# A change to a kernel

A Trainium2 kernel in raw Bass. Each change is traced through the code before it is run; then its result is given, and at the end why.

## The inputs

From the reference program:

~~~python
kernel_name = 'mk_adj_preln_d4_adj_r2_f03cf6'
~~~

The reference program's inputs, by name, type and shape:

~~~text
x: float32 [4096, 128]
adj: float32 [4096, 4096]
L0_gnn_W: float32 [128, 128]
L0_gnn_b: float32 [128]
L1_gnn_W: float32 [128, 128]
L1_gnn_b: float32 [128]
L2_gnn_weight: float32 [128, 128]
L2_gnn_a_l: float32 [128]
L2_gnn_a_r: float32 [128]
L2_gnn_b: float32 [128]
L3_gnn_gat_W: float32 [3, 128, 128]
L3_gnn_gat_a: float32 [3, 256, 1]
L3_gnn_edge_Wih: float32 [384, 128]
L3_gnn_edge_Whh: float32 [384, 128]
L3_gnn_edge_bih: float32 [384]
L3_gnn_edge_bhh: float32 [384]
L3_gnn_node_Wih: float32 [384, 128]
L3_gnn_node_Whh: float32 [384, 128]
L3_gnn_node_bih: float32 [384]
L3_gnn_node_bhh: float32 [384]
~~~

## The kernel

This version passes the check below. Parts that the changes do not touch are left out, as marked.

~~~python
import itertools
import math
from contextlib import ExitStack
import concourse.bass as bass
from concourse import mybir
from concourse.alu_op_type import AluOpType as ALU
ACT = mybir.ActivationFunctionType
AX = mybir.AxisListType
F32 = mybir.dt.float32
F32R = mybir.dt.float32r
BF16 = mybir.dt.bfloat16
I32 = mybir.dt.int32
FP8 = mybir.dt.float8e4
P = 128
N = 4096
T = N // P
W = 512
C = N // W
Q = W // P
G = T // Q
UNIT = Q * W
HEADS = 3
EPS = 1e-5
# ... lines 24 to 34 left out
SCORES = 2 * HEADS
# ... lines 36 to 41 stand in the diff
AHEAD = 2
EARLY = T - 2 * Q
PLACES = 3
MARGIN = 20.0
# ... lines 46 to 53 stand in the diff
NORM_STEPS, NORM_SUMS, NORM_EXP = 19, 3, 16
PREP_HEAD, PREP_PARTS, PREP_STEPS, PREP_ACT = 9, 2, 10, 8
SLOW_STEPS = 1
CELL_A, CELL_STEPS = 3, 6
def at(c, step, off, size):
    if isinstance(c, int):
        return slice(step * c + off, step * c + off + size)
    return bass.ds(c * step + off, size)
class Steps:
    def __init__(self, eng, sem, k, c):
        self.eng, self.sem, self.k, self.base, self.n = eng, sem, k, c * k, 0
    def inc(self, instruction):
        self.n += 1
        instruction.then_inc(self.sem, 1)
    def link(self, instruction):
        self.inc(instruction)
# ... lines 70 to 79 stand in the diff
            return ctx.enter_context(nc.sbuf_tensor(name, shape, dt))
        def sem(name):
            return ctx.enter_context(nc.semaphore(name))
# ... lines 83 to 85 left out
        bank = [ctx.enter_context(nc.psum_tensor(f"bank{i}", [P, W], F32)) for i in range(8)]
        a_lo = shared("a_lo", [P, G * UNIT], F32R)
        ring = sb("ring", [P, G * UNIT])
        x = sb("x", [P, N])
        s_hi = shared("s_hi", [P, N], F32R)
        reg1 = sb("reg1", [P, N])
        s_lo = shared("s_lo", [P, N], F32R)
        reg2 = sb("reg2", [P, N])
        h_hi = shared("h_hi", [P, N], F32R)
        reg3 = sb("reg3", [P, N + T])
        h_lo = shared("h_lo", [P, N], F32R)
        reg4 = sb("reg4", [P, N + W])
        a_hi = shared("a_hi", [P, 8192], F32R)
        work = sb("work", [P, 8192])
        outT = sb("outT", [P, W])
        hn = sb("hn", [P, W])
        hT = sb("hT", [P, W])
        wts = sb("wts", [P, 10 * P])
        gru = sb("gru", [P, 4 * 3 * P])
        cols = sb("cols", [P, 21])
        diag = sb("diag", [P, T])
        ident = sb("ident", [P, P])
        ident_r = sb("ident_r", [P, P], F32R)
        ones = sb("ones", [P, P])
# ... lines 110 to 114 left out
        b2all = sb("b2all", [P, P])
        wel = sb("wel", [P, P])
        wlr = sb("wlr", [P, 2])
        wa = sb("wa", [P, SCORES])
        gb = sb("gb", [P, 8])
        dinv0 = sb("dinv0", [P, T])
        dinv1 = sb("dinv1", [P, T])
# ... lines 122 to 124 left out
        bnst = sb("bnst", [P, C * 6])
        bnmv = sb("bnmv", [P, 6])
        elr = sb("elr", [P, 2 * T])
# ... lines 128 to 143 left out
        w0t, w1t, w2, w2t = (wts[:, i * P:(i + 1) * P] for i in range(4))
# ... lines 145 to 149 left out
        rows = reg4[0:1, 0:2 * P]
        degp = reg4[:, 512:512 + 2 * T]
        deg = reg4[:, 1024:1024 + 7 * T]
# ... lines 153 to 158 stand in the diff
        def gat_acc(c, i):
            b = (0, 5)[c % 2] + i // 2
            return bank[b][:, (i % 2) * 256:(i % 2) * 256 + P + 1]
        SP = 7680
# ... lines 163 to 165 left out
        def plus_minus(region, b):
            both = region[:, b * (UNIT // 2):(b + 1) * (UNIT // 2)]
# ... lines 168 to 173 left out
        SPLIT = (Q - WHOLE) * W
        def edge_hi(n):
            first = (MASKS - 1) * UNIT // 2 + (n % HIGHS) * SPLIT
# ... lines 177 to 181 left out
        VT = T * HEADS * WINDOWS
# ... lines 183 to 194 left out
        THREE = HEADS * W
# ... lines 196 to 213 left out
        LAST = HEADS - 1
# ... lines 215 to 219 left out
        def tile_high(n):
            first = THREE + cut_index(n) % PLACES * W
            return s_lo[:, first:first + W]
        def cell_state(p, c):
# ... lines 224 to 231 stand in the diff
        NODE = ("deg", "agg0", "agg1", "gat")
        s_ln, s_root, s_hturn, s_hT, s_proj, s_pkeep = (
            {p: sem(f"{p}_{what}") for p in NODE}
            for what in ("norm_steps", "norm_root", "h_turned", "hT_kept", "projected", "projection_kept"))
        s_pkeep_act = sem("agg1_projection_kept_act")
        s_scale = {p: sem(f"{p}_scale_steps") for p in ("agg0", "agg1")}
# ... lines 238 to 247 stand in the diff
        s_gmax, s_grelu, s_gexp, s_gy = sem("gat_max"), sem("gat_relu"), sem("gat_exp"), sem("gat_weights")
        s_gmm = s_mm["gat"]
        s_hkept = sem("gat_h_kept")
        s_fix = {p: sem(f"{p}_diagonal_cleared") for p in ("edge", "out")}
# ... lines 252 to 270 left out
        s_src, s_gm, s_ga, s_gv, s_ct, s_res = ({p: sem(f"{p}_{what}") for p in ("edge", "out")}
                                                for what in ("cell_source", "gates_multiplied", "gates_tanh",
                                                             "gates_steps", "cell_turned", "result"))
# ... lines 274 to 281 stand in the diff
                arrival[p, n] = landed[n % SLOTS[p]]
        def mask_load(n):
            if n < MLOADS:
# ... lines 285 to 290 stand in the diff
        def ring_at(p, g, off=0, size=UNIT, c=0):
            slot = (c * G + g) % SLOTS[p]
# ... lines 293 to 298 left out
        PARTS = ("edge", "out")
        def guards_loaded(c):
            return s_guards[c % 2], 16 * (c // 2 + 1)
# ... lines 302 to 326 stand in the diff
            def store_masks(n):
                sp.wait_ge(s_made, n + 1)
                sp.dma_start(masks_d[n * P:(n + 1) * P, :], made[n % MASKS][2]).then_inc(s_stored[n % MASKS], 16)
            def load_masks(n):
                b, _ = mask_load(n)
                if n < MASKS:
                    sp.wait_ge(s_mm["edge"], C * G)
                elif n < MLOADS + MASKS:
                    sp.wait_ge(s_mm["norm"], n - MASKS + 1)
                elif n < 2 * MLOADS:
                    sp.wait_ge(s_ct["edge"], C)
# ... lines 338 to 344 stand in the diff
                load("edge", n)
# ... lines 346 to 355 left out
            def spread(first_row, c, dst):
                return sp.dma_start(dst.rearrange("p (k i) -> p k i", k=HEADS),
                                    lines_d[first_row:first_row + HEADS, c * W:(c + 1) * W].unsqueeze(0)
                                    .to_broadcast([P, HEADS, W]))
# ... lines 360 to 401 left out
        def _(pool):
# ... lines 403 to 416 left out
        def _(act):
            def root(p, c):
                act.wait_ge(s_ln[p], c * LN_STEPS[p] + LN_ROOT[p])
                if p == "gat":
                    act.activation(rstd[:, Q:2 * Q], rstd[:, 0:Q], ACT.Ln).then_inc(s_log, 1)
                    act.wait_ge(s_log, c + 1)
# ... lines 423 to 458 stand in the diff
                tiles_ = slice(first, end)
# ... lines 460 to 476 stand in the diff
                    for g in range(G):
                        if c > 1 and g == 1:
                            finish_hT(p, c - 1)
                        if c > 1 and g == 4:
                            project_keep(p, c - 2)
                        if c > 0 and g == 3:
# ... lines 483 to 508 stand in the diff
                act.activation(reg2[:, at(c, W, -W, W)], bank[3][:, :], ACT.Copy).then_inc(s_hT["gat"], 1)
            def keep_h(c):
                act.wait_ge(s_ln["gat"], c * LN_STEPS["gat"])
                act.activation(reg1[:, at(c, W, -W, W)], hn[:, :], ACT.Relu).then_inc(s_hkept, 1)
# ... lines 513 to 711 left out
        def _(dve):
            def spread(ap, n, axis=2):
# ... lines 714 to 720 stand in the diff
                dve.memset(wconst[:, WINDOWS + b:WINDOWS + b + 1], float(WINDOWS - b))
            dve.wait_ge(s_pc, 3)
            dve.tensor_scalar(offdiag[:, :], ident[:, :], -1.0, 1.0, ALU.mult, ALU.add)
# ... lines 724 to 747 stand in the diff
                for q in range(Q):
                    last = dve.bn_stats(stats[:, q * 6:(q + 1) * 6], x[:, at(c, W, q * P, P)])
                s.link(last)
                hold(dve)
                for q in range(Q):
# ... lines 753 to 806 stand in the diff
                s.done()
            def bn_norm(g):
                if g:
                    dve.wait_ge(s_bnturn, g)
# ... lines 811 to 817 stand in the diff
                    last = dve.scalar_tensor_tensor(xq, bank[2][:, q * P:(q + 1) * P], dinv[:, at(c, Q, q - Q, 1)],
                                                    xq, ALU.mult, ALU.add)
# ... lines 820 to 852 stand in the diff
                            agg_project(p, c - 1)
                        if c > 0 and g == 6:
                            dve.wait_ge(s_hturn[p], c - 1)
                            s.inc(norm_out(s, p, c - 1, c))
                            s.done()
                        dve.wait_ge(s_ahi[p], n + 1)
# ... lines 859 to 872 stand in the diff
# ... lines 873 to 875 left out
            def gat_nodes_in(c, s):
                e = el02[:, at(c, Q, -Q, Q)]
                dve.wait_ge(s_mm["gat"], c * G)
# ... lines 879 to 886 left out
                for q in range(Q):
                    xq = x[:, at(c, W, q * P - W, P)]
# ... lines 889 to 902 left out
                s = Steps(dve, s_pkeep["gat"], U_STEPS, c - 1)
# ... lines 904 to 938 left out
                s = Steps(dve, s_ln["gat"], LN_STEPS["gat"], c - 1)
# ... lines 940 to 942 left out
                        sa = Steps(dve, s_ln["agg1"], LN_STEPS["agg1"], C - 1)
# ... lines 944 to 1048 left out
            s = Steps(dve, s_ln["gat"], LN_STEPS["gat"], C - 1)
# ... lines 1050 to 1056 left out
                    s = Steps(dve, s_gv["edge"], CELL_STEPS, c - 2)
# ... lines 1058 to 1074 left out
            s = Steps(dve, s_gv["edge"], CELL_STEPS, C - 2)
# ... lines 1076 to 1134 left out
            s = Steps(dve, s_gv["edge"], CELL_STEPS, C - 1)
# ... lines 1136 to 1261 left out
        def _(pe):
            def turn(dst, src, m=P):
# ... lines 1264 to 1272 stand in the diff
                                 start=True, stop=True)
# ... lines 1274 to 1282 stand in the diff
                    pe.wait_ge(s_hkept, c)
                    src = reg1[:, at(c, W, -W, W)]
# ... lines 1285 to 1302 stand in the diff
                    pe.wait_ge(s_pkeep_act, c - 1)
                    pe.matmul(bank[5][:, :], wel[:, :], hT[:, :], start=True, stop=True)
                    for q in range(Q):
                        pe.matmul(bank[6][:, 2 * q:2 * q + 2], hT[:, q * P:(q + 1) * P], wlr[:, :],
                                  start=True, stop=True)
                    for q in range(Q):
                        last = pe.matmul(bank[4][:, q * P:(q + 1) * P], hT[:, q * P:(q + 1) * P], w2,
                                         start=True, stop=True)
                else:
                    pe.wait_ge(s_pkeep_act, C)
                    pe.wait_ge(s_pkeep[p], (c - 1) * U_STEPS)
                    for q in range(Q):
# ... lines 1315 to 1329 stand in the diff
                    if c > 1:
                        pe.wait_ge(s_ne, (c - 2) * NORM_STEPS + NORM_SUMS)
                else:
                    pe.wait_ge(s_ln[p], (c - 1) * LN_STEPS[p])
                hold(pe)
                turn(bank[0 if p == "norm" and c == C else 2], outT, m).then_inc(s_turn[p], 1)
            def own_rows(acc, c):
                for q in range(Q):
                    t = c * Q + q
# ... lines 1339 to 1351 stand in the diff
                    for g in range(G):
# ... lines 1353 to 1364 stand in the diff
                        if c == 0 and g == 7 or c > 0 and g == 2:
# ... lines 1366 to 1375 left out
                        last.then_inc(s_mm[p], 1)
# ... lines 1377 to 1380 left out
                        if c > 0 and g == 5:
# ... lines 1382 to 1390 stand in the diff
                elif c == 1:
                    pe.wait_ge(s_pkeep_act, C)
                    pe.wait_ge(s_pkeep["agg1"], C)
                else:
                    pe.wait_ge(s_sum["agg1"], C)
                for g in range(G):
# ... lines 1397 to 1413 left out
                    if c > 1 and g == 4:
# ... lines 1415 to 1420 stand in the diff
                if g == 0:
                    if c > 1:
                        pe.wait_ge(s_sum["edge"], c - 1)
                        pe.wait_ge(s_src["edge"], c - 1)
                    elif c == 1:
                        pe.wait_ge(s_hT["gat"], C)
# ... lines 1427 to 1439 left out
                    part, tile = ring_at("edge", g, q * W, W, c=c), slice(t * P, (t + 1) * P)
# ... lines 1441 to 1636 left out
~~~

## The check

Each version is built for the chip and then run in the instruction-level simulator with its race detector on. The run must end, and the outputs must be finite and agree with the reference within bounds. A version can fail by a data race, a semaphore race, a deadlock, NaN or inf, wrong values, a read of memory that it has not written, or a refusal by the build. The simulator fills memory that was never written with NaN and refuses most reads of bytes that still belong to an earlier tile.

## Change 1, to the kernel above

~~~diff
--- before.py
+++ after.py
@@ -36,6 +36,9 @@
 RING_EDGE = 6
 RING_OUT = 4
 MASKS = 4
+UNIT_SLOTS = 6
+ROW_SLOTS = 5
+HALVES = 2 * T
 MLOADS = 8
 HIGHS = 3
 TILES = 7
@@ -46,8 +49,10 @@
 GBUFS = 3
 WINDOW_MIN = 2.3e-19
 ROUND = 12582912.0
-LN_STEPS = {"deg": 5, "agg0": 6, "agg1": 6, "gat": 10}
-LN_ROOT = {"deg": 3, "agg0": 4, "agg1": 4, "gat": 9}
+DEG_STEPS, DEG_ROOT = 5, 3
+LN_FIRST = 4
+LN_STEPS = {"agg0": 6, "agg1": 6, "gat": 10}
+LN_ROOT = {"agg0": 4, "agg1": 4, "gat": 9}
 GAT_TAKEN = 5
 U_STEPS = 7
 EDGE_STEPS = 4
@@ -70,10 +75,6 @@
         self.eng.wait_ge(self.sem, self.base + self.n)
     def done(self):
         assert self.n == self.k, (self.sem, self.n)
-def over_chunks(eng, body):
-    body(0, True)
-    with eng.Fori(1, C) as c:
-        body(c, False)
 def build(nc, x_d, rows_d, cols_d, diag_d, w_d, gru_d, col_d, row_d, masks_d, lines_d, xs_d, hs_d, out_d):
     with ExitStack() as ctx:
         def sb(name, shape, dt=F32):
@@ -153,6 +154,11 @@
         def gunit(g):
             b = g % GBUFS
             return work[:, b * UNIT:(b + 1) * UNIT]
+        first_stats, first_mv = reg4[:, 2048:2048 + 6 * T], reg4[:, 2304:2304 + 2 * T]
+        first_rstd, b0all = reg4[:, 2432:2432 + 3 * T], reg4[:, 2560:2560 + P]
+        first_hT = [hT[:, :], hn[:, :], outT[:, :]]
+        def layer_hn(c):
+            return (hn, outT)[c % 2]
         xw = reg3[:, :].rearrange("p (t f) -> p t f", f=P + 1)
         def by_dve(n):
             return 2 if n % 2 else 1
@@ -224,8 +230,10 @@
             return reg2[:, at(c, W, -W, W)] if p == "edge" else h_chunk
         s_passed = sem("waits_passed")
         s_const, s_xin = sem("constants_loaded"), sem("x_loaded")
-        s_rows = [sem(f"row_tile_loaded{i}") for i in range(4)]
+        s_rows = [sem(f"row_half_loaded{i}") for i in range(G)]
+        s_gru = sem("cell_weights_loaded")
         s_unit = [sem(f"unit_loaded{i}") for i in range(G)]
+        s_gb = sem("gate_biases")
         s_pc, s_dc, s_pw, s_dw = sem("pool_constants"), sem("dve_constants"), sem("weights_made"), sem("weights_kept")
         s_degd, s_dega, s_degs = sem("degree_half_dve"), sem("degree_half_act"), sem("degree_steps")
         s_degr = sem("degree_root")
@@ -238,10 +246,10 @@
         s_log = sem("gat_norm_log")
         s_bnstat = sem("bn_statistics")
         s_bn, s_bnroot, s_bnnorm, s_bnturn = sem("bn_steps"), sem("bn_root"), sem("bn_normalised"), sem("bn_turned")
-        s_ahi, s_alo = ({p: sem(f"{p}_unit_{what}") for p in ("agg0", "agg1")} for what in ("high", "low"))
+        s_ahi, s_alo = ({p: sem(f"{p}_unit_{what}") for p in ("agg1",)} for what in ("high", "low"))
         PASSES = ("agg0", "agg1", "gat", "edge", "norm", "out")
         s_mm = {p: sem(f"{p}_unit_multiplied") for p in PASSES}
-        s_sum, s_turn = ({p: sem(f"{p}_{what}") for p in ("agg0", "agg1", "edge", "norm")}
+        s_sum, s_turn = ({p: sem(f"{p}_{what}") for p in ("agg1", "edge", "norm")}
                          for what in ("sum_kept", "sum_turned"))
         s_e02 = sem("gat_exponentials")
         s_xone, s_xscale = sem("gat_ones_column"), sem("gat_projection_scaled")
@@ -274,8 +282,9 @@
         s_store = sem("out_stored")
         def hold(eng):
             eng.sem_inc(s_passed, 1)
-        SLOTS = {"agg0": G, "agg1": G, "gat": G, "edge": RING_EDGE, "out": RING_OUT}
-        arrival, landed = {}, [0] * G
+        SLOTS = {"agg1": G, "gat": G, "edge": RING_EDGE, "out": RING_OUT}
+        arrival = {}
+        landed = [16 * len(range(slot, C * G, UNIT_SLOTS)) if slot < UNIT_SLOTS else 0 for slot in range(G)]
         for p in SLOTS:
             for n in range(C * G):
                 landed[n % SLOTS[p]] += 16
@@ -285,6 +294,21 @@
                 return n % MASKS, 16 * (n // MASKS + 1)
             b = n % MLOADS
             return b, 16 * (n // MLOADS + (2 if b < MASKS else 0))
+        def block_unit(g, c):
+            return g * C + c
+        def row_half(t, half):
+            slot = (2 * t + half) % ROW_SLOTS
+            if slot < G - UNIT_SLOTS:
+                return ring[:, (UNIT_SLOTS + slot) * UNIT:(UNIT_SLOTS + slot + 1) * UNIT]
+            slot -= G - UNIT_SLOTS - 1
+            return work[:, slot * UNIT:(slot + 1) * UNIT]
+        def row_summed(t, half):
+            if t < Q:
+                return s_dega, 2 * t + half + 1
+            return (s_dega, t + Q + 1) if half else (s_degd, t - Q + 1)
+        def block_slot(g, c):
+            n = block_unit(g, c)
+            return n % UNIT_SLOTS, 16 * (n // UNIT_SLOTS + 1)
         def loaded(p, c, g):
             n = c * G + g
             return s_unit[n % SLOTS[p]], arrival[p, n]
@@ -302,25 +326,40 @@
         block = ctx.enter_context(nc.Block())
         @block.sync
         def _(sp):
-            sp.dma_start(x[:, :].rearrange("p (t f) -> p t f", f=P),
-                         x_d.rearrange("(t p) f -> p t f", p=P)).then_inc(s_xin, 16)
-            for dst, src in ((wts, w_d), (cols, col_d), (rows, row_d), (gru, gru_d), (diag, diag_d)):
+            for half in (slice(0, T // 2), slice(T // 2, T)):
+                sp.dma_start(x[:, :].rearrange("p (t f) -> p t f", f=P)[:, half, :],
+                             x_d.rearrange("(t p) f -> p t f", p=P)[:, half, :]).then_inc(s_xin, 16)
+            for dst, src in ((cols, col_d), (rows, row_d), (wts, w_d), (diag, diag_d)):
                 sp.dma_start(dst[:, :], src).then_inc(s_const, 16)
-            for s in range(4):
-                sp.dma_start(ring[:, s * N:(s + 1) * N], rows_d[s * P:(s + 1) * P, :]).then_inc(s_rows[s], 16)
-            with sp.Fori(1, C) as c:
-                for s in range(4):
-                    sp.wait_ge(s_degd, c * 4 + (s - 3))
-                    sp.wait_ge(s_dega, c * 4 + (s - 3))
-                    sp.dma_start(ring[:, s * N:(s + 1) * N], rows_d[at(c, W, s * P, P), :]).then_inc(s_rows[s], 16)
-            user = {}
+            def load_row(r):
+                t, half = r // 2, r % 2
+                if r >= ROW_SLOTS:
+                    sp.wait_ge(*row_summed((r - ROW_SLOTS) // 2, (r - ROW_SLOTS) % 2))
+                sp.dma_start(row_half(t, half),
+                             rows_d[t * P:(t + 1) * P, half * UNIT:(half + 1) * UNIT]).then_inc(s_rows[r % G], 16)
+            def load_unit(u):
+                g, c = u // C, u % C
+                n, slot = c * G + g, u % UNIT_SLOTS
+                if u >= UNIT_SLOTS:
+                    sp.wait_ge(s_mm["agg0"], u - UNIT_SLOTS + 1)
+                sp.dma_start(ring[:, slot * UNIT:(slot + 1) * UNIT],
+                             cols_d[n * P:(n + 1) * P, :]).then_inc(s_unit[slot], 16)
+            for r in range(2 * Q):
+                load_row(r)
+            for u in range(C * G):
+                load_unit(u)
+                if u + 2 * Q < HALVES:
+                    load_row(u + 2 * Q)
+                if u == G:
+                    sp.dma_start(gru[:, :], gru_d).then_inc(s_gru, 16)
+            user = {u % UNIT_SLOTS: ("agg0", u) for u in range(C * G - UNIT_SLOTS, C * G)}
             def load(p, n):
                 slot = n % SLOTS[p]
                 if slot in user:
                     sp.wait_ge(*unit_read(*user[slot]))
                 else:
-                    sp.wait_ge(s_degd, T - 3 + slot // 2)
-                    sp.wait_ge(s_dega, T - 3 + slot // 2)
+                    sp.wait_ge(*row_summed(T - 1, 0))
+                    sp.wait_ge(*row_summed(T - 1, 1))
                 user[slot] = (p, n)
                 sp.dma_start(ring[:, slot * UNIT:(slot + 1) * UNIT],
                              cols_d[n * P:(n + 1) * P, :]).then_inc(s_unit[slot], 16)
@@ -338,7 +377,7 @@
                 else:
                     sp.wait_ge(s_mm["norm"], n - MLOADS + 1)
                 sp.dma_start(kept[b][2], masks_d[n * P:(n + 1) * P, :]).then_inc(s_mload[b], 16)
-            for p in ("agg0", "agg1", "gat"):
+            for p in ("agg1", "gat"):
                 for n in range(C * G):
                     load(p, n)
             for n in range(RING_EDGE):
@@ -423,36 +462,62 @@
                     act.activation(rstd[:, 2 * Q:3 * Q], rstd[:, Q:2 * Q], ACT.Exp, scale=-0.5).then_inc(s_root[p], 1)
                 else:
                     act.activation(rstd[:, Q:2 * Q], rstd[:, 0:Q], ACT.Sqrt).then_inc(s_root[p], 1)
-            def keep_hT(p, c, first, func):
-                act.wait_ge(s_hturn[p], c + 1)
-                if not first:
-                    act.wait_ge(s_proj[p], c)
-                elif p != "deg":
-                    act.wait_ge(s_proj[NODE[NODE.index(p) - 1]], C)
-                act.activation(hT[:, :], bank[3][:, :], func).then_inc(s_hT[p], 1)
-            def deg_body(c, first):
-                for s in range(4):
-                    act.wait_ge(s_rows[s], c * 16 + 16)
-                    if s or not first:
-                        act.wait_ge(s_dega, c * 4 + s)
-                    act.activation(work[:, 0:N // 2], ring[:, s * N + N // 2:(s + 1) * N], ACT.Copy,
-                                   accum_out=degp[:, at(c, 2 * Q, 2 * s + 1, 1)]).then_inc(s_dega, 1)
-                    if s == 0:
-                        root("deg", c)
-                    if s == 2:
-                        keep_hT("deg", c, first, ACT.Relu)
-            over_chunks(act, deg_body)
-            act.wait_ge(s_degs, 3)
-            act.activation(deg[:, 3 * T:5 * T], deg[:, T:3 * T], ACT.Sqrt).then_inc(s_degr, 1)
             def project_keep(p, c):
                 act.wait_ge(s_proj[p], c + 1)
                 if p == "agg0":
-                    act.activation(reg3[:, at(c, W, 0, W)], bank[4][:, :], ACT.Identity,
+                    act.activation(reg3[:, at(c, W, 0, W)], bank[c][:, :], ACT.Identity,
                                    bias=cols[:, 0:1]).then_inc(s_pkeep[p], 1)
                 else:
                     act.activation(xw[:, at(c, Q, 0, Q), 0:P], bank[4][:, :].rearrange("p (q f) -> p q f", q=Q), ACT.Copy)
                     act.activation(reg4[:, at(c, W, 0, W)], bank[5][:, :], ACT.Copy,
                                    scale=1 - SLOPE).then_inc(s_pkeep_act, 1)
+            def row_sum(t, half=1):
+                act.wait_ge(s_rows[2 * (t % Q) + half], 16 * (t // Q + 1))
+                _, count = row_summed(t, half)
+                if count > 1:
+                    act.wait_ge(s_dega, count - 1)
+                act.activation(work[:, 0:UNIT], row_half(t, half), ACT.Copy,
+                               accum_out=degp[:, 2 * t + half:2 * t + half + 1]).then_inc(s_dega, 1)
+            def degree_root(g):
+                act.wait_ge(s_degs, g * DEG_STEPS + DEG_ROOT)
+                d = deg[:, :].rearrange("p (s t) -> p s t", t=T)[:, :, g * Q:(g + 1) * Q]
+                act.activation(d[:, 3:5, :], d[:, 1:3, :], ACT.Sqrt).then_inc(s_degr, 1)
+            def support_hT(c):
+                act.wait_ge(s_hturn["deg"], c + 1)
+                if c >= 3:
+                    act.wait_ge(s_proj["deg"], c - 2)
+                act.activation(first_hT[c % 3], bank[c % 4][:, :], ACT.Relu).then_inc(s_hT["deg"], 1)
+            row_sum(0, 0)
+            row_sum(0, 1)
+            act.wait_ge(s_ln["deg"], 3)
+            act.activation(first_rstd[:, T:2 * T], first_rstd[:, 0:T], ACT.Sqrt).then_inc(s_root["deg"], 1)
+            row_sum(1, 0)
+            for c in range(C):
+                support_hT(c)
+                if c + 3 < 2 * Q:
+                    row_sum((c + 3) // 2, (c + 3) % 2)
+            degree_root(0)
+            for g in range(1, G):
+                for q in range(Q):
+                    row_sum(g * Q + q)
+                degree_root(g)
+            def layer_hT(c):
+                act.wait_ge(s_hturn["agg0"], c + 1)
+                act.wait_ge(s_proj["deg"] if c == 0 else s_proj["agg0"], c if c else C)
+                act.activation(hT[:, :], bank[c][:, :], ACT.Relu).then_inc(s_hT["agg0"], 1)
+            for c in range(C):
+                if c > 2:
+                    project_keep("agg0", c - 3)
+                if c > 1:
+                    layer_hT(c - 2)
+                root("agg0", c)
+            project_keep("agg0", C - 3)
+            layer_hT(C - 2)
+            project_keep("agg0", C - 2)
+            layer_hT(C - 1)
+            project_keep("agg0", C - 1)
+            act.wait_ge(s_bn, 2)
+            act.activation(bnmv[:, 3:4], bnmv[:, 2:3], ACT.Sqrt).then_inc(s_bnroot, 1)
             def exponentials(first, end):
                 act.wait_ge(s_pkeep["agg1"], end // Q)
                 v = elr[:, 2 * first:2 * end].rearrange("p (t h) -> p h t", h=2)
@@ -460,17 +525,17 @@
                 act.activation(el02[:, tiles_], v[:, 0, :], ACT.Exp, scale=SLOPE).then_inc(s_e02, 1)
                 act.activation(ew02[:, tiles_], v[:, 1, :], ACT.Exp, scale=SLOPE).then_inc(s_e02, 1)
                 act.activation(er08[:, tiles_], v[:, 1, :], ACT.Copy, scale=1 - SLOPE).then_inc(s_e02, 1)
-            for p in ("agg0", "agg1"):
+            for p in ("agg1",):
                 def finish_hT(p, c):
                     act.wait_ge(s_hturn[p], c)
-                    act.wait_ge(s_proj["deg" if p == "agg0" else "agg0"], C)
+                    act.wait_ge(s_proj["agg0"], C)
                     act.wait_ge(s_proj[p], c - 1)
                     act.activation(hT[:, :], bank[3][:, :], ACT.Relu).then_inc(s_hT[p], 1)
                 def keep_sum(p, c):
                     act.wait_ge(s_mm[p], c * G)
                     if c > 1:
                         act.wait_ge(s_turn[p], c - 1)
-                    elif p == "agg1":
+                    else:
                         act.wait_ge(s_bnturn, C)
                     act.activation(outT[:, :], bank[(c - 1) % 2][:, :], ACT.Copy).then_inc(s_sum[p], 1)
                 for c in range(C):
@@ -483,26 +548,17 @@
                             keep_sum(p, c)
                         if c > 0 and g == 5:
                             root(p, c - 1)
-                        if p == "agg1" and c == C - 1 and g == 6:
+                        if c == C - 1 and g == 6:
                             exponentials(0, EARLY)
                         act.wait_ge(*loaded(p, c, g))
                         if g >= 4 or c:
                             act.wait_ge(s_mm[p], c * G + (g - 3))
-                        elif p == "agg1":
-                            act.wait_ge(s_mm["agg0"], G * C - 3 + g)
                         elif g == 0:
                             act.wait_ge(s_dega, T)
                         act.activation(a_hi[:, (g % 4) * UNIT:(g % 4 + 1) * UNIT],
                                        ring[:, ring_at(p, g)], ACT.Copy).then_inc(s_ahi[p], 1)
                 finish_hT(p, C - 1)
                 keep_sum(p, C)
-                if p == "agg0":
-                    project_keep(p, C - 2)
-                    root(p, C - 1)
-                    finish_hT(p, C)
-                    project_keep(p, C - 1)
-                    act.wait_ge(s_bn, 2)
-                    act.activation(bnmv[:, 3:4], bnmv[:, 2:3], ACT.Sqrt).then_inc(s_bnroot, 1)
             act.wait_ge(s_pkeep_act, EARLY // Q)
             def store_hT(c):
                 act.wait_ge(s_hturn["gat"], c)
@@ -714,7 +770,7 @@
                 shape = [P, ap.shape[1]]
                 shape.insert(axis, n)
                 return ap.unsqueeze(axis).to_broadcast(shape)
-            s = Steps(dve, s_dc, 2, 0)
+            s = Steps(dve, s_dc, 1, 0)
             dve.memset(inv32[:, :], 1.0 / 32)
             for b in range(WINDOWS):
                 dve.memset(wconst[:, b:b + 1], STEP * b + LIFT)
@@ -724,24 +780,28 @@
             dve.tensor_copy(ident_r[:, :], ident[:, :])
             s.inc(dve.tensor_reduce(select[:, :], ident[:, :].rearrange("p (q m) -> p m q", q=Q)[:, 0:ECOLS, :],
                                     AX.X, ALU.add))
-            dve.wait_ge(s_const, 16 * 5)
-            for cell in range(2):
-                bi, bh = 9 + 6 * cell, 12 + 6 * cell
-                dve.tensor_tensor(gb[:, 4 * cell:4 * cell + 2], cols[:, bi:bi + 2], cols[:, bh:bh + 2], ALU.add)
-                dve.tensor_copy(gb[:, 4 * cell + 2:4 * cell + 3], cols[:, bi + 2:bi + 3])
-                last = dve.tensor_copy(gb[:, 4 * cell + 3:4 * cell + 4], cols[:, bh + 2:bh + 3])
-            s.link(last)
             s.done()
-            gb_v = gb[:, :].rearrange("p (c g) -> p c g", g=4)[:, :, 0:2]
-            s = Steps(dve, s_dw, 2, 0)
-            s.inc(dve.tensor_scalar(gb_v, gb_v, 0.5, None, ALU.mult))
-            dve.wait_ge(s_pw, 1)
-            dve.tensor_copy(wlr[:, :], bank[7][:, 0:2])
-            dve.tensor_copy(wel[:, :], bank[7][:, 0:1].to_broadcast([P, P]))
-            dve.tensor_copy(wa[:, :].rearrange("p (h k) -> p h k", h=2),
-                            bank[7][:, 2:2 + SCORES].rearrange("p (k h) -> p h k", h=2))
-            s.inc(dve.tensor_copy(b2all[:, :], bank[6][:, 0:P]))
-            s.done()
+            def constants():
+                dve.wait_ge(s_const, 16 * 4)
+                for cell in range(2):
+                    bi, bh = 9 + 6 * cell, 12 + 6 * cell
+                    dve.tensor_tensor(gb[:, 4 * cell:4 * cell + 2], cols[:, bi:bi + 2], cols[:, bh:bh + 2], ALU.add)
+                    dve.tensor_copy(gb[:, 4 * cell + 2:4 * cell + 3], cols[:, bi + 2:bi + 3])
+                    last = dve.tensor_copy(gb[:, 4 * cell + 3:4 * cell + 4], cols[:, bh + 2:bh + 3])
+                s = Steps(dve, s_gb, 1, 0)
+                s.link(last)
+                s.done()
+                gb_v = gb[:, :].rearrange("p (c g) -> p c g", g=4)[:, :, 0:2]
+                s = Steps(dve, s_dw, 2, 0)
+                s.inc(dve.tensor_scalar(gb_v, gb_v, 0.5, None, ALU.mult))
+                dve.wait_ge(s_pw, 1)
+                dve.tensor_copy(wlr[:, :], bank[7][:, 0:2])
+                dve.tensor_copy(wel[:, :], bank[7][:, 0:1].to_broadcast([P, P]))
+                dve.tensor_copy(wa[:, :].rearrange("p (h k) -> p h k", h=2),
+                                bank[7][:, 2:2 + SCORES].rearrange("p (k h) -> p h k", h=2))
+                dve.tensor_copy(b0all, bank[6][:, P:2 * P])
+                s.link(dve.tensor_copy(b2all[:, :], bank[6][:, 0:P]))
+                s.done()
             def per_tile(ap):
                 return ap.rearrange("p (q f) -> p q f", q=Q)
             def norm_in(s, c):
@@ -753,54 +813,96 @@
                     last = dve.bn_aggr(mv[:, q * 2:(q + 1) * 2], stats[:, q * 6:(q + 1) * 6])
                 s.link(last)
                 s.inc(dve.tensor_scalar(rstd[:, 0:Q], mv[:, 1:2 * Q:2], EPS, None, ALU.add))
-            def norm_out(s, p, c, cc):
+            def norm_out(s, p, c, cc, dst=hn):
                 dve.wait_ge(s_root[p], cc)
                 if p != "gat":
                     s.link(dve.reciprocal(rstd[:, 2 * Q:3 * Q], rstd[:, Q:2 * Q]))
                 for q in range(Q):
-                    last = dve.tensor_scalar(hn[:, q * P:(q + 1) * P], x[:, at(c, W, q * P, P)],
+                    last = dve.tensor_scalar(dst[:, q * P:(q + 1) * P], x[:, at(c, W, q * P, P)],
                                              mv[:, 2 * q:2 * q + 1], rstd[:, 2 * Q + q:2 * Q + q + 1],
                                              ALU.subtract, ALU.mult)
                 return last
-            dve.wait_ge(s_xin, 16)
-            def deg_body(c, first):
-                s = Steps(dve, s_ln["deg"], LN_STEPS["deg"], c)
-                for t in range(4):
-                    if t == 0:
-                        norm_in(s, c)
-                    if t == 1:
-                        if not first:
-                            dve.wait_ge(s_hturn["deg"], c)
-                        s.inc(norm_out(s, "deg", c, c + 1))
-                        s.done()
-                    dve.wait_ge(s_rows[t], c * 16 + 16)
-                    dve.tensor_reduce(degp[:, at(c, 2 * Q, 2 * t, 1)], ring[:, t * N:t * N + N // 2],
-                                      AX.X, ALU.add).then_inc(s_degd, 1)
+            def row_sum(t):
+                dve.wait_ge(s_rows[2 * (t % Q)], 16 * (t // Q + 1))
+                dve.tensor_reduce(degp[:, 2 * t:2 * t + 1], row_half(t, 0), AX.X, ALU.add).then_inc(s_degd, 1)
+            def degrees(g):
+                s = Steps(dve, s_degs, DEG_STEPS, g)
+                for half in range(2):
+                    dve.wait_ge(*row_summed((g + 1) * Q - 1, half))
+                tiles_ = slice(g * Q, (g + 1) * Q)
+                parts = degp[:, :].rearrange("p (t h) -> p h t", h=2)
+                d = [deg[:, i * T + g * Q:i * T + (g + 1) * Q] for i in range(5)]
+                both = deg[:, :].rearrange("p (s t) -> p s t", t=T)[:, :, tiles_]
+                s.link(dve.tensor_tensor(d[0], parts[:, 0, tiles_], parts[:, 1, tiles_], ALU.add))
+                s.link(dve.tensor_scalar(d[0], d[0], 1.0, None, ALU.add))
+                dve.tensor_scalar(d[2], d[0], 1.0e-30, None, ALU.max)
+                s.inc(dve.scalar_tensor_tensor(d[1], d[0], 0.0, d[0], ALU.is_equal, ALU.add))
+                dve.wait_ge(s_degr, g + 1)
+                s.link(dve.reciprocal(both[:, 5:7, :], both[:, 3:5, :]))
+                dve.scalar_tensor_tensor(dinv0[:, tiles_], d[0], 0.0, both[:, 5, :], ALU.not_equal, ALU.mult)
+                s.link(dve.scalar_tensor_tensor(dinv1[:, tiles_], d[0], 0.0, both[:, 6, :], ALU.is_gt, ALU.mult))
+                s.done()
+                dve.wait_ge(s_pkeep["deg"], g + 1)
+                dve.tensor_tensor(per_tile(reg1[:, g * W:(g + 1) * W]), per_tile(reg3[:, g * W:(g + 1) * W]),
+                                  spread(dinv0[:, tiles_], P), ALU.mult).then_inc(s_scale["agg0"], 1)
+            s = Steps(dve, s_ln["deg"], LN_FIRST + C, 0)
+            for t in range(T):
+                if t % (T // 2) == 0:
+                    dve.wait_ge(s_xin, 16 if t == 0 else 32)
+                last = dve.bn_stats(first_stats[:, t * 6:(t + 1) * 6], x[:, t * P:(t + 1) * P])
+            s.link(last)
+            for t in range(T):
+                last = dve.bn_aggr(first_mv[:, 2 * t:2 * t + 2], first_stats[:, t * 6:(t + 1) * 6])
+            s.link(last)
+            s.inc(dve.tensor_scalar(first_rstd[:, 0:T], first_mv[:, 1:2 * T:2], EPS, None, ALU.add))
+            constants()
+            dve.wait_ge(s_root["deg"], 1)
+            s.link(dve.reciprocal(first_rstd[:, 2 * T:3 * T], first_rstd[:, T:2 * T]))
+            def support_keep(c):
                 dve.wait_ge(s_proj["deg"], c + 1)
-                dve.tensor_copy(reg3[:, at(c, W, 0, W)], bank[4][:, :]).then_inc(s_pkeep["deg"], 1)
-            over_chunks(dve, deg_body)
-            s = Steps(dve, s_degs, 5, 0)
-            dve.wait_ge(s_degd, T)
-            dve.wait_ge(s_dega, T)
-            degp_v = degp[:, :].rearrange("p (t h) -> p h t", h=2)
-            s.link(dve.tensor_tensor(deg[:, 0:T], degp_v[:, 0, :], degp_v[:, 1, :], ALU.add))
-            s.link(dve.tensor_scalar(deg[:, 0:T], deg[:, 0:T], 1.0, None, ALU.add))
-            dve.tensor_scalar(deg[:, 2 * T:3 * T], deg[:, 0:T], 1.0e-30, None, ALU.max)
-            s.inc(dve.scalar_tensor_tensor(deg[:, T:2 * T], deg[:, 0:T], 0.0, deg[:, 0:T], ALU.is_equal, ALU.add))
-            dve.wait_ge(s_degr, 1)
-            s.link(dve.reciprocal(deg[:, 5 * T:7 * T], deg[:, 3 * T:5 * T]))
-            dve.scalar_tensor_tensor(dinv0[:, :], deg[:, 0:T], 0.0, deg[:, 5 * T:6 * T], ALU.not_equal, ALU.mult)
-            s.link(dve.scalar_tensor_tensor(dinv1[:, :], deg[:, 0:T], 0.0, deg[:, 6 * T:7 * T], ALU.is_gt, ALU.mult))
+                dve.tensor_tensor(per_tile(reg3[:, c * W:(c + 1) * W]), per_tile(bank[4 + c % 4][:, :]),
+                                  spread(b0all, Q, 1), ALU.add).then_inc(s_pkeep["deg"], 1)
+            for c in range(C):
+                for t in range(c * Q, (c + 1) * Q):
+                    last = dve.tensor_scalar(reg2[:, t * P:(t + 1) * P], x[:, t * P:(t + 1) * P],
+                                             first_mv[:, 2 * t:2 * t + 1], first_rstd[:, 2 * T + t:2 * T + t + 1],
+                                             ALU.subtract, ALU.mult)
+                s.inc(last)
+                if c > 2:
+                    support_keep(c - 3)
             s.done()
-            def scale(p, g):
-                s = Steps(dve, s_scale[p], 3, g)
-                dinv = (dinv0 if p == "agg0" else dinv1)[:, g * Q:(g + 1) * Q]
-                if p == "agg0":
-                    src = reg3[:, g * W:(g + 1) * W]
-                else:
-                    dve.wait_ge(s_bnturn, g + 1)
-                    src = bank[2][:, :]
-                s.link(dve.tensor_tensor(per_tile(hn[:, :]), per_tile(src), spread(dinv, P), ALU.mult))
+            for c in range(C - 3, C):
+                support_keep(c)
+            degrees(0)
+            for g in range(1, G):
+                for q in range(Q):
+                    row_sum(g * Q + q)
+                degrees(g)
+            def layer_stats(c):
+                dve.wait_ge(s_pkeep["agg0"], c + 1)
+                dve.bn_stats(bnst[:, 6 * c:6 * c + 6], reg3[:, c * W:(c + 1) * W]).then_inc(s_bnstat, 1)
+            for c in range(C):
+                s = Steps(dve, s_ln["agg0"], LN_STEPS["agg0"], c)
+                dve.wait_ge(s_mm["agg0"], block_unit(G - 1, c) + 1)
+                for q in range(Q):
+                    xq = x[:, c * W + q * P:c * W + (q + 1) * P]
+                    last = dve.scalar_tensor_tensor(xq, bank[c][:, q * P:(q + 1) * P],
+                                                    dinv0[:, c * Q + q:c * Q + q + 1], xq, ALU.mult, ALU.add)
+                s.link(last)
+                norm_in(s, c)
+                if c > 3:
+                    layer_stats(c - 4)
+                if c > 1:
+                    dve.wait_ge(s_hturn["agg0"], c - 1)
+                s.inc(norm_out(s, "agg0", c, c + 1, layer_hn(c)))
+                s.done()
+            for c in range(C - 4, C):
+                layer_stats(c)
+            def scale(g):
+                s = Steps(dve, s_scale["agg1"], 3, g)
+                dve.wait_ge(s_bnturn, g + 1)
+                s.link(dve.tensor_tensor(per_tile(hn[:, :]), per_tile(bank[2][:, :]),
+                                         spread(dinv1[:, g * Q:(g + 1) * Q], P), ALU.mult))
                 s.link(dve.tensor_copy(s_hi[:, g * W:(g + 1) * W], hn[:, :]))
                 s.link(dve.tensor_tensor(s_lo[:, g * W:(g + 1) * W], hn[:, :],
                                         s_hi[:, g * W:(g + 1) * W].bitcast(F32), ALU.subtract))
@@ -811,7 +913,7 @@
                 dve.tensor_scalar(outT[:, :], reg3[:, g * W:(g + 1) * W], bnmv[:, 0:1], bnmv[:, 5:6],
                                   ALU.subtract, ALU.mult).then_inc(s_bnnorm, 1)
             def agg_nodes_in(p, c, s):
-                dinv = dinv0 if p == "agg0" else dinv1
+                dinv = dinv1
                 dve.wait_ge(s_turn[p], c)
                 for q in range(Q):
                     xq = x[:, at(c, W, q * P - W, P)]
@@ -820,33 +922,28 @@
                 s.link(last)
                 norm_in(s, c - 1)
             def agg_project(p, c):
-                if p == "agg0":
-                    dve.wait_ge(s_pkeep[p], c)
-                    dve.bn_stats(bnst[:, at(c, 6, -6, 6)], reg3[:, at(c, W, -W, W)]).then_inc(s_bnstat, 1)
-                else:
-                    dve.wait_ge(s_proj[p], c)
-                    dve.tensor_copy(elr[:, at(c, 2 * Q, -2 * Q, 2 * Q)], bank[6][:, 0:2 * Q]).then_inc(s_pkeep[p], 1)
-            for p in ("agg0", "agg1"):
-                if p == "agg1":
-                    s = Steps(dve, s_bn, 4, 0)
-                    dve.wait_ge(s_bnstat, C)
-                    s.link(dve.bn_aggr(bnmv[:, 0:2], bnst[:, :]))
-                    s.inc(dve.tensor_scalar(bnmv[:, 2:3], bnmv[:, 1:2], float(N) / (N - 1), None, ALU.mult))
-                    dve.wait_ge(s_bnroot, 1)
-                    s.link(dve.tensor_scalar(bnmv[:, 4:5], bnmv[:, 3:4], 1.0e-6, None, ALU.add))
-                    s.link(dve.reciprocal(bnmv[:, 5:6], bnmv[:, 4:5]))
-                    s.done()
-                    bn_norm(0)
+                dve.wait_ge(s_proj[p], c)
+                dve.tensor_copy(elr[:, at(c, 2 * Q, -2 * Q, 2 * Q)], bank[6][:, 0:2 * Q]).then_inc(s_pkeep[p], 1)
+            s = Steps(dve, s_bn, 4, 0)
+            dve.wait_ge(s_bnstat, C)
+            s.link(dve.bn_aggr(bnmv[:, 0:2], bnst[:, :]))
+            s.inc(dve.tensor_scalar(bnmv[:, 2:3], bnmv[:, 1:2], float(N) / (N - 1), None, ALU.mult))
+            dve.wait_ge(s_bnroot, 1)
+            s.link(dve.tensor_scalar(bnmv[:, 4:5], bnmv[:, 3:4], 1.0e-6, None, ALU.add))
+            s.link(dve.reciprocal(bnmv[:, 5:6], bnmv[:, 4:5]))
+            s.done()
+            bn_norm(0)
+            for p in ("agg1",):
                 for c in range(C):
                     s = Steps(dve, s_ln[p], LN_STEPS[p], c - 1)
-                    if p == "agg1" and c == 1:
+                    if c == 1:
                         dve.memset(xw[:, :, P:P + 1], 1.0).then_inc(s_xone, 1)
                     for g in range(G):
                         n = c * G + g
                         if c == 0:
-                            if p == "agg1" and g + 1 < G:
+                            if g + 1 < G:
                                 bn_norm(g + 1)
-                            scale(p, g)
+                            scale(g)
                         if c > 0 and g == 4:
                             agg_nodes_in(p, c, s)
                         if c > 1 and g == 5:
@@ -859,14 +956,6 @@
                         dve.tensor_tensor(a_lo[:, ring_at(p, g)], ring[:, ring_at(p, g)],
                                           a_hi[:, (g % 4) * UNIT:(g % 4 + 1) * UNIT].bitcast(F32),
                                           ALU.subtract).then_inc(s_alo[p], 1)
-                if p == "agg0":
-                    agg_project(p, C - 1)
-                    s = Steps(dve, s_ln[p], LN_STEPS[p], C - 1)
-                    agg_nodes_in(p, C, s)
-                    dve.wait_ge(s_hturn[p], C - 1)
-                    s.inc(norm_out(s, p, C - 1, C))
-                    s.done()
-                    agg_project(p, C)
             spv, smv = (a.rearrange("p (t e) -> p t e", e=EPAD) for a in (sp_all, sm_all))
             def clear_tables():
                 dve.wait_ge(s_mm["agg1"], G * C)
@@ -1264,9 +1353,11 @@
                 for q in range(Q):
                     last = pe.transpose(dst[:, q * m:(q + 1) * m], src[0:m, q * P:(q + 1) * P], ident[0:m, 0:m])
                 return last
-            pe.wait_ge(s_const, 16 * 5)
+            pe.wait_ge(s_const, 16 * 4)
             pe.wait_ge(s_pc, 3)
-            pe.matmul(bank[6][:, 0:P], ones[0:1, :], rows[0:1, P:2 * P], start=True, stop=True)
+            for layer, half in ((0, 1), (1, 0)):
+                pe.matmul(bank[6][:, layer * P:(layer + 1) * P], ones[0:1, :], rows[0:1, half * P:(half + 1) * P],
+                          start=True, stop=True)
             pe.matmul(bank[7][:, 0:2], w2t, cols[:, 1:3], start=True, stop=True)
             for k in range(HEADS):
                 last = pe.matmul(bank[7][:, 2 + 2 * k:4 + 2 * k], gat_wt[k], cols[:, 3 + 2 * k:5 + 2 * k],
@@ -1274,9 +1365,9 @@
             last.then_inc(s_pw, 1)
             def turn_h(p, c):
                 pe.wait_ge(s_ln[p], c * LN_STEPS[p])
-                if not (isinstance(c, int) and c == 1):
+                if c > 1:
                     pe.wait_ge(s_hT[p], c - 1)
-                elif p != "deg":
+                else:
                     pe.wait_ge(s_hT[NODE[NODE.index(p) - 1]], C)
                 src = hn
                 if p == "gat":
@@ -1285,18 +1376,7 @@
                 turn(bank[3], src).then_inc(s_hturn[p], 1)
             def project(p, c):
                 pe.wait_ge(s_hT[p], c)
-                if p == "deg":
-                    if not (isinstance(c, int) and c == 1):
-                        pe.wait_ge(s_pkeep[p], c - 1)
-                    for q in range(Q):
-                        o = bank[4][:, q * P:(q + 1) * P]
-                        pe.matmul(o, ones[0:1, :], rows[0:1, 0:P], start=True, stop=False)
-                        last = pe.matmul(o, hT[:, q * P:(q + 1) * P], w0t, start=False, stop=True)
-                elif p == "agg0":
-                    pe.wait_ge(s_pkeep["deg"], C)
-                    pe.wait_ge(s_pkeep[p], c - 1)
-                    last = pe.matmul(bank[4][:, :], w1t, hT[:, :], start=True, stop=True)
-                elif p == "agg1":
+                if p == "agg1":
                     pe.wait_ge(s_pkeep["agg0"], C)
                     pe.wait_ge(s_dw, 2)
                     pe.wait_ge(s_pkeep[p], c - 1)
@@ -1315,15 +1395,62 @@
                         last = pe.matmul(bank[4][:, q * SCORES:(q + 1) * SCORES], reg2[:, at(c, W, q * P - W, P)],
                                          wa[:, :], start=True, stop=True)
                 last.then_inc(s_proj[p], 1)
-            def deg_body(c, first):
-                turn_h("deg", c + 1)
-                project("deg", c + 1)
-            pe.wait_ge(s_ln["deg"], LN_STEPS["deg"])
-            turn(bank[3], hn).then_inc(s_hturn["deg"], 1)
-            project("deg", 1)
-            with pe.Fori(2, C + 1) as c:
-                turn_h("deg", c)
-                project("deg", c)
+            def support_turn(c):
+                pe.wait_ge(s_ln["deg"], LN_FIRST + c + 1)
+                if c >= 4:
+                    pe.wait_ge(s_hT["deg"], c - 3)
+                turn(bank[c % 4], reg2[:, c * W:(c + 1) * W]).then_inc(s_hturn["deg"], 1)
+            def support_project(c):
+                pe.wait_ge(s_hT["deg"], c + 1)
+                if c == 2:
+                    pe.wait_ge(s_dw, 2)
+                if c >= 4:
+                    pe.wait_ge(s_pkeep["deg"], c - 3)
+                for q in range(Q):
+                    last = pe.matmul(bank[4 + c % 4][:, q * P:(q + 1) * P], first_hT[c % 3][:, q * P:(q + 1) * P],
+                                     w0t, start=True, stop=True)
+                last.then_inc(s_proj["deg"], 1)
+            def block(g, c):
+                pe.wait_ge(s_scale["agg0"], g + 1)
+                slot, count = block_slot(g, c)
+                pe.wait_ge(s_unit[slot], count)
+                for q in range(Q):
+                    for i in range(Q):
+                        o, t = bank[c][:, i * P:(i + 1) * P], g * Q + q
+                        first = slot * UNIT + q * W + i * P
+                        last = pe.matmul(o, ring[:, first:first + P],
+                                         reg1[:, t * P:(t + 1) * P], start=t == 0 and i == 0,
+                                         stop=t == T - 1 and i == Q - 1)
+                    if q == 0 and g == c:
+                        for i in range(Q):
+                            t = c * Q + i
+                            pe.matmul(bank[c][:, i * P:(i + 1) * P], ident[:, :], reg1[:, t * P:(t + 1) * P],
+                                      start=False, stop=False)
+                last.then_inc(s_mm["agg0"], 1)
+            def layer_turn(c):
+                pe.wait_ge(s_ln["agg0"], (c + 1) * LN_STEPS["agg0"])
+                turn(bank[c], layer_hn(c)).then_inc(s_hturn["agg0"], 1)
+            def layer_project(c):
+                pe.wait_ge(s_hT["agg0"], c + 1)
+                pe.matmul(bank[c][:, :], w1t, hT[:, :], start=True, stop=True).then_inc(s_proj["agg0"], 1)
+            support_turn(0)
+            for c in range(C):
+                if c + 1 < C:
+                    support_turn(c + 1)
+                support_project(c)
+            pe.wait_ge(s_pkeep["deg"], C)
+            for g in range(G):
+                for c in range(C):
+                    block(g, c)
+                    if g == G - 1 and c > 2:
+                        layer_project(c - 3)
+                    if g == G - 1 and c > 1:
+                        layer_turn(c - 2)
+            layer_project(C - 3)
+            layer_turn(C - 2)
+            layer_project(C - 2)
+            layer_turn(C - 1)
+            layer_project(C - 1)
             def turn_sum(p, c, m=P):
                 pe.wait_ge(s_sum[p], c)
                 if p == "norm":
@@ -1339,13 +1466,13 @@
                     o = acc[:, q * P:(q + 1) * P]
                     pe.matmul(o, s_hi[:, t * P:(t + 1) * P], ident_r[:, :], start=False, stop=False)
                     pe.matmul(o, s_lo[:, t * P:(t + 1) * P], ident_r[:, :], start=False, stop=False)
-            for p in ("agg0", "agg1"):
+            for p in ("agg1",):
                 def turn_bn(g):
                     pe.wait_ge(s_bnnorm, g + 1)
                     if g:
                         pe.wait_ge(s_scale["agg1"], 3 * (g - 1) + 1)
                     else:
-                        pe.wait_ge(s_ln["agg0"], C * LN_STEPS["agg0"])
+                        pe.wait_ge(s_pkeep["agg0"], C)
                     turn(bank[2], outT).then_inc(s_bnturn, 1)
                 for c in range(C):
                     acc = bank[c % 2]
@@ -1353,12 +1480,10 @@
                         if g == 0:
                             if c > 1:
                                 pe.wait_ge(s_sum[p], c - 1)
-                            elif p == "agg1":
-                                pe.wait_ge(s_sum["agg0"], C - 1 + c)
                         if c == 0:
-                            if p == "agg1" and g == 0:
+                            if g == 0:
                                 turn_bn(0)
-                            if p == "agg1" and g + 1 < G:
+                            if g + 1 < G:
                                 turn_bn(g + 1)
                             pe.wait_ge(s_scale[p], 3 * (g + 1))
                         pe.wait_ge(s_alo[p], c * G + g + 1)
@@ -1382,9 +1507,6 @@
                             turn_h(p, c)
                 project(p, C - 1)
                 turn_sum(p, C)
-                if p == "agg0":
-                    turn_h(p, C)
-                    project(p, C)
             for c in range(C):
                 if c > 1:
                     pe.wait_ge(s_ln["gat"], (c - 2) * LN_STEPS["gat"] + GAT_TAKEN)
@@ -1415,6 +1537,7 @@
                         project("gat", c - 1)
             turn_h("gat", C - 1)
             project("gat", C - 1)
+            pe.wait_ge(s_gru, 16)
             def edge_unit(n):
                 c, g, b = n // G, n % G, n % MASKS
                 eacc, nacc = bank[c % 2], bank[2 + c % 2]
~~~

### Trace

1. Hunks in order.
   - Constants: UNIT_SLOTS 6, ROW_SLOTS 5, HALVES 64; DEG_STEPS 5, DEG_ROOT 3, LN_FIRST 4. `over_chunks` goes.
   - Views: `first_stats`, `first_mv`, `first_rstd`, `b0all` in reg4; `first_hT` (hT, hn, outT); `layer_hn` (hn/outT).
   - Semaphores: 8 `s_rows`, new `s_gru` and `s_gb`; agg0 leaves `s_ahi`, `s_alo`, `s_sum`, `s_turn`.
   - Slots: `landed` seeded; `row_half`, `row_summed`, `block_slot` added.
   - SP: x in two DMAs on `s_xin`; four constant DMAs; interleaved row halves and units; gru later.
   - ACT: row sums, degree roots, support and layer activations; agg1 loop alone.
   - DVE: s_dc 1 step, `constants`, whole-x statistics, `degrees(g)`, layer norm, agg1 alone.
   - PE: two bias matmuls, support turns and projections, `block(g, c)` over eight banks, `s_gru` wait.

2. Sizes: P=128, W=512, C=8, Q=4, G=8, T=32, UNIT=2048. In reg4, rows take 0:256, degp 512:576, deg 1024:1248, first_stats 2048:2240, first_mv 2304:2368, first_rstd 2432:2528, b0all 2560:2688. All are disjoint and inside 4608.

3. Row slots: r = 2t+half, slot r%5. Slots 0 and 1 give ring units 6 and 7. Slots 2 to 4 subtract 8-6-1=1 and give work units 1 to 3. ACT's scrap is `work[:, 0:UNIT]`, unit 0, and agg0 units use ring units 0 to 5. No overlap.

4. Row counts. `s_rows[r % G]` reaches 16*(r//8+1), and the readers ask `16 * (t // Q + 1)`; for r=9, t=4, half 1, both are 32 on semaphore 1. Can r and r+8 be in flight together? Load r+5 first waits for the sum of r, and it stands before r+8 in SP's order, so row r was consumed already. `row_summed` gives dega 1..8 for t<4, then t+5 (9 to 36), and degd 1..28. ACT sums r=0,1,2, then c+3 for c=0..4, r=3..7, in that order.

5. Unit counts. Unit u uses slot u%6; u≥6 waits `s_mm["agg0"] >= u-5`, the release of u-6. `block_slot` gives 16*(u//6+1). `landed` starts at 176 for slots 0-3 (11 loads), 160 for 4-5 and 0 for 6-7: 64 loads in all. The agg1 load into slots 6 and 7 waits degd 28 and dega 36, past the last ring rows 60 and 61. The body of `unit_read` is left out.

6. Deadlock between rows and units? Block g needs scale g+1, hence rows up to 8g+7, the last of which is issued after unit 8g-1. That unit waits for mm 8g-6, a block of group g-1. For g=1: row 15 follows unit 7, which needs mm 2 and scale 1 from rows 0..7. Progress holds.

7. First-layer steps: `s_ln["deg"]` goes 1 (stats), 2 (aggr), 3 (eps), 4 (reciprocal), then 5..12. ACT waits 3 and PE waits 5+c; `done` expects 12. `constants()` has its own local `s`, so the outer one survives.

8. The x load. SP issues, with nothing between:
   `for half in (slice(0, T // 2), slice(T // 2, T)):` ... `.then_inc(s_xin, 16)`.
   DVE reads tile 0 after `dve.wait_ge(s_xin, 16 if t == 0 else 32)`. Can 16 be reached without the whole first half? Each DMA has 128 partitions outermost, so it runs on 16 engines, each posting +1 as its own share lands. The Trainium skill's DMA page says two DMAs in flight sharing a semaphore can fill each other's count, and that only the full count tells that data landed. With 15 engines done for half 0 and one done for both halves, s_xin is 16 while one engine's share of half 0 is missing. The one queue does not order this: completion is not FIFO per issuing engine.

9. Does some other line close it? Before the first `bn_stats` DVE runs its constants and `dve.wait_ge(s_pc, 3)`, which is about pool constants, not x. The wait on s_const lies in `constants()`, after the statistics. Tiles 16..31 wait for 32, the full total of both, so they are safe. Tiles 0..15 hang on an ambiguous 16. The old code had one x DMA and one wait of 16, so this is new. It stays open.

10. s_const also has four DMAs in flight, but PE and DVE wait for `16 * 4`, the total of all four. That is sound. Whether any left-out line still asks for 80, or s_dc 2, is not visible.

11. PSUM in support: turns use banks 0-3 and c≥4 waits `s_hT >= c-3`; projections use banks 4-7 and c≥4 waits `s_pkeep >= c-3`. Banks 6 and 7 hold weight products until `if c == 2: pe.wait_ge(s_dw, 2)`; bank 5 at c=1 holds none. The `s.link` after b2all covers the b0all copy before `support_keep`.

12. Accumulation in `block`: start only at t=0, i=0 clears the bank's bits; columns i=1..3 then overwrite, later t add. The identity rows enter after q=0 when g==c, with bits already set, even at g=c=0. The PE may enter only after `s_pkeep["deg"] >= 8`. Output is node by feature, so DVE's `dinv0` scalar per partition fits.

13. Layer tail. c=2: DVE waits hturn 1, PE turns 0 after block(7,2), which needs s_ln 6, and ACT has already done root 0. ACT's project_keep(c-3), layer_hT(c-2), root(c) matches PE's project(c-3), turn(c-2), and both end at 7. hT reuse waits `s_proj["agg0"] >= c`. hn/outT reuse waits hturn c-1. Steps are 1, then 2,3,4, then 5,6, agreeing with 6 and root 4.

14. Degrees: 5 steps per g, root at 3, `s_degr` g+1. reg3 is overwritten by `project_keep("agg0")` only after blocks of g=7, which need scale 8. reg1 reads finish before agg1's `scale`.

15. Entry to agg1: `turn_bn(0)` waits `s_pkeep["agg0"] >= 8`, releasing banks 0 to 7; `bn_norm(0)` follows `s_bnstat` 8. ACT's a_hi write waits only dega 32 of 36, but ACT has already passed `s_bn` 2, later than all row sums. gru is covered for the PE by `s_gru` 16.

16. Weighing: slots, banks and step counts close. The fault is the wait for 16 on `s_xin` with 32 coming from two unordered DMAs. It is met at the first statistics and exists on every run, since both DMAs are issued back to back. The underlying data hazard on x is its consequence, but the wait itself, which increments of either DMA can satisfy, is what a semaphore check should meet first. Forecast: a semaphore race on `s_xin`.

Verdict before the run: it fails with a semaphore race (chance of passing: 14 in 100).

### Result

The version failed with a semaphore race.

~~~text
SemaphoreRace: DVE (I-4840) waits for semaphore $102 x_loaded >= 16, which can be met by SP (I-52) (incremented it to 16) and also by SP (I-53) (incremented it to 32): on hardware the wait may pass after either.
~~~

## Trying a fix

Step 8 of the trace found it: DVE's wait for `x_loaded` ($102) >= 16 before tile 0 can be met by SP's I-52 or I-53, the two x DMAs that share `s_xin`. Each half needs its own semaphore, with each DVE wait at 16.

~~~diff
--- before.py
+++ after.py
@@ -230,5 +230,5 @@
             return reg2[:, at(c, W, -W, W)] if p == "edge" else h_chunk
         s_passed = sem("waits_passed")
-        s_const, s_xin = sem("constants_loaded"), sem("x_loaded")
+        s_const, s_xin, s_xrest = sem("constants_loaded"), sem("x_loaded"), sem("x_rest_loaded")
         s_rows = [sem(f"row_half_loaded{i}") for i in range(G)]
         s_gru = sem("cell_weights_loaded")
@@ -327,7 +327,7 @@
         @block.sync
         def _(sp):
-            for half in (slice(0, T // 2), slice(T // 2, T)):
+            for half, arrived in ((slice(0, T // 2), s_xin), (slice(T // 2, T), s_xrest)):
                 sp.dma_start(x[:, :].rearrange("p (t f) -> p t f", f=P)[:, half, :],
-                             x_d.rearrange("(t p) f -> p t f", p=P)[:, half, :]).then_inc(s_xin, 16)
+                             x_d.rearrange("(t p) f -> p t f", p=P)[:, half, :]).then_inc(arrived, 16)
             for dst, src in ((cols, col_d), (rows, row_d), (wts, w_d), (diag, diag_d)):
                 sp.dma_start(dst[:, :], src).then_inc(s_const, 16)
@@ -849,5 +849,5 @@
             for t in range(T):
                 if t % (T // 2) == 0:
-                    dve.wait_ge(s_xin, 16 if t == 0 else 32)
+                    dve.wait_ge(s_xin if t == 0 else s_xrest, 16)
                 last = dve.bn_stats(first_stats[:, t * 6:(t + 1) * 6], x[:, t * P:(t + 1) * P])
             s.link(last)
~~~

Each x semaphore now receives one DMA's 16 increments, so DVE's wait at t = 0 covers the first half and the wait at t = 16 covers the second. The split into two DMAs stays. One semaphore is added, which likely fits. The race came at the first statistics, so a later fault may still be hidden, for instance in a left-out wait that keeps an old count; the printed row and unit counts close. Chance of passing: 72 in 100.

The patched version passed the check.

The pass confirms that the race on the x wait is gone, and that one more semaphore fits and no later fault shows in this check; the patched version was not run on a chip. The patch cures the fault, keeps the split into two DMAs and adds no wait. "Each half needs its own semaphore" is too strong: one wait for 32 before tile 0 would also do, though tiles 0 to 15 would then wait for the second half as well.

## Why change 1 failed

The rule that decides comes from the Trainium skill's DMA page: while two DMAs in flight share a semaphore, a count below their full total does not show that the first has landed, and the issuing queue does not order their completion. Before the change a single x DMA stood behind the wait, so its count was unambiguous. By that page a chip could be harmed too: `bn_stats` could read x before it lands. Not run.

The trace in hindsight. The forecast before the first run was right. Step 8 decided it, and step 9 looked for another wait on x and found none before the first `bn_stats`. Steps 5, 4 and 7 hold on recount: 11 or 10 unit loads per slot (64), `s_dega` to 36, `s_degd` to 28, and 12 steps on `s_ln["deg"]`. Step 5 left `unit_read` open, and step 10 left open whether unseen lines still ask for 80 on `s_const` or 2 on `s_dc`. The patched version differs from the failing one only in the x semaphores, so its pass settles those doubts for this check. The trace named no second fault.

To carry over. Check each wait on a semaphore that several DMAs increment, above all after one DMA has been split. Where a later DMA's increments are ordered neither after the wait nor after the increments that the wait is meant to count, a count below the full total of those DMAs does not show that the first has landed.
